# A change to a kernel

A Trainium2 kernel in Tile. Each change is traced through the code before it is run; then its result is given, and at the end why.

## The inputs

From the reference program:

~~~python
kernel_name = 'mk_adj_preln_d2_adj_256_6af9d3'
~~~

The reference program's inputs, by name, type and shape:

~~~text
x: float32 [128, 128, 256]
adj: float32 [128, 128, 128]
L0_gnn_weight: float32 [256, 256]
L0_gnn_bias: float32 [256]
L1_gnn_fc_w: float32 [256, 2048]
L1_gnn_fc_b: float32 [2048]
L1_gnn_q_w: float32 [256, 1]
L1_gnn_q_b: float32 [1]
L1_gnn_k_w: float32 [256, 1]
L1_gnn_k_b: float32 [1]
L1_gnn_fp_w: float32 [2048, 256]
L1_gnn_fp_b: float32 [256]
~~~

## The kernel

This version passes the check below. Lines that stand in the diff are not repeated here, as marked.

~~~python
from contextlib import ExitStack
import concourse.bass as bass
import concourse.tile as tile
from concourse import mybir
from concourse.bass import ts
# ... lines 6 to 11 stand in the diff
PSUM = bass.MemoryType.PSUM
P = 128
D = 256
NC = D // P
# ... lines 16 to 368 stand in the diff
~~~

## The check

Each version is built for the chip and then run in the instruction-level simulator with its race detector on. The run must end, and the outputs must be finite and agree with the reference within bounds. A version can fail by a data race, a semaphore race, a deadlock, NaN or inf, wrong values, a read of memory that it has not written, or a refusal by the build. The simulator fills memory that was never written with NaN and refuses most reads of bytes that still belong to an earlier tile. Tile gives a tile its slot at its first write; tiles of one tag take their slots in the order in which the code first writes them, while other ready work may be reordered; a deadlock over slots is found when the kernel is built. The race detector takes semaphore waits and drains, with what follows from them, as order. Queue order serves between TensorE's matmuls and transposes, except in the row-tile case below; on another engine it does not order a compute instruction's write after an earlier compute instruction's read, whatever the distance. It also counts as data races, when nothing orders them, two engines on one PSUM bank and 32-partition quadrant, reads included; two matmuls from different row tiles of one tiling mode into one bank and quadrant; and two Pool instructions in which different Q7 cores both read or both write the same 16 partitions, the cores being counted from each operand's start partition. A wait on an engine's compute instruction covers its earlier compute instructions. Most reads of SBUF or PSUM bytes last written under another tensor's name are refused, padding included.

## Change 1, to the kernel above

~~~diff
--- before.py
+++ after.py
@@ -6,6 +6,10 @@
 from concourse.masks import make_identity
 from concourse._compat import with_exitstack
 FP = mybir.dt.float32
+FPR = mybir.dt.float32r
+HP = mybir.dt.float16
+BF = mybir.dt.bfloat16
+I32 = mybir.dt.int32
 AF = mybir.ActivationFunctionType
 ALU = mybir.AluOpType
 AX = mybir.AxisListType
@@ -16,353 +20,635 @@
 H = 8
 HD = H * D
 GB = 4
-Q = 32
 NEG = -1000000000.0
 EPS = 1e-5
+W2 = 2 * (D + D + 2)
+PARTS = 3
+QK = 2 * H
+RG = QK * PARTS
+KR = 2 * RG
+H2_S = 2.0**11
+W_S = 2.0**13
+V_S = 2.0**-18
+AT_S = 2.0**15
+PERIOD = 9.6
+STEP = 0.001
+def _at(iteration, time):
+    return iteration * PERIOD + time
+GRAPH = {
+    "logits": _at(-2, 4.55),
+    "masked_0": _at(-2, 5.2),
+    "masked_1": _at(-2, 6.0),
+    "lowest": _at(-2, 7.0),
+    "leaky_0": _at(-2, 7.5),
+    "leaky_1": _at(-2, 8.8),
+    "exp_0": _at(-2, 8.2),
+    "exp_1": _at(-2, 8.6),
+    "exp_2": _at(-2, 9.0),
+    "exp_3": _at(-1, 0.0),
+    "exp_4": _at(-1, 0.4),
+    "exp_5": _at(-1, 0.8),
+    "exp_6": _at(-1, 1.9),
+    "exp_7": _at(-1, 2.3),
+    "inverse": _at(-1, 2.7),
+    "normalised": _at(-1, 3.0),
+    "a_hi": _at(-1, 4.9),
+    "a_lo": _at(-1, 5.9),
+    "a_turn": _at(-1, 8.3),
+    "v_0": _at(0, 0.0),
+    "v_hi_0": _at(0, 1.35),
+    "v_lo_0": _at(0, 1.9),
+    "v_1": _at(0, 1.3),
+    "v_hi_1": _at(0, 2.65),
+    "v_lo_1": _at(0, 3.2),
+    "v_2": _at(0, 5.0),
+    "v_hi_2": _at(0, 6.35),
+    "v_lo_2": _at(0, 6.9),
+    "v_3": _at(0, 6.3),
+    "v_hi_3": _at(0, 7.65),
+    "v_lo_3": _at(0, 8.2),
+    "attend_0": _at(1, 2.6),
+    "attend_1": _at(1, 7.6),
+    "z": _at(1, 9.1),
+}
+GROUP = {
+    "load_x": _at(-14, 0),
+    "load_adj": _at(-14, 0.1),
+    "stats0_01": _at(-13, 4.2),
+    "stats0_23": _at(-12, 4.2),
+    "norm0": _at(-12, 8.4),
+    "shift0": _at(-11, 0.1),
+    "relu0_01": _at(-11, 4.8),
+    "relu0_23": _at(-11, 6.9),
+    "bias": _at(-11, 8.4),
+    "ah_0": _at(-10, 3.9),
+    "ah_hi_0": _at(-10, 4.9),
+    "ah_lo_0": _at(-10, 5.4),
+    "ah_1": _at(-10, 8.9),
+    "ah_hi_1": _at(-9, 1.8),
+    "ah_lo_1": _at(-9, 2.3),
+    "layer0_0": _at(-8, 3.9),
+    "x1_0": _at(-8, 5.1),
+    "layer0_1": _at(-7, 3.9),
+    "x1_1": _at(-7, 5.1),
+    "mask": _at(-8, 8.4),
+    "stats1_01": _at(-7, 4.2),
+    "stats1_23": _at(-6, 4.2),
+    "norm1": _at(-6, 8.4),
+    "shift1": _at(-5, 0.1),
+    "relu1_01": _at(-5, 4.8),
+    "relu1_23": _at(-5, 6.9),
+    "h2_hi": _at(-4, 4.8),
+    "h2_lo": _at(-4, 5.8),
+    "h2_turn": _at(-4, 7.1),
+    "qk": _at(-3, 2.6),
+    "qk_sum": _at(-3, 3.8),
+    "qk_parts": _at(-3, 3.9),
+    "parts_turn": _at(-3, 8.9),
+    "sides": _at(-2, 1.6),
+    "spread_0": _at(-2, 1.7),
+    "spread_1": _at(-2, 5.9),
+    "bias1": _at(0, 8.4),
+    "squash": _at(6, 5.0),
+    "finish": _at(6, 8.4),
+}
+SETUP = _at(-4, 4.0)
 @with_exitstack
 def gnn_then_gat_kernel(
     ctx: ExitStack,
     tc: tile.TileContext,
     x: bass.AP,
     adj: bass.AP,
-    w0: bass.AP,
-    b0: bass.AP,
-    fc_w: bass.AP,
-    fc_b: bass.AP,
-    q_w: bass.AP,
-    q_b: bass.AP,
-    k_w: bass.AP,
-    k_b: bass.AP,
-    fp_w: bass.AP,
-    fp_b: bass.AP,
+    heads_w: bass.AP,
+    cols: bass.AP,
+    rows: bass.AP,
     out: bass.AP,
 ):
     nc = tc.nc
-    NG = x.shape[0] // GB
+    NG = x.shape[0]
+    NI = NG * GB
+    NK = HD // P
     const = ctx.enter_context(tc.tile_pool(name="const", bufs=1))
-    io = ctx.enter_context(tc.tile_pool(name="io", bufs=2))
+    gp = ctx.enter_context(tc.tile_pool(name="group", bufs=2))
+    at = ctx.enter_context(tc.tile_pool(name="graph", bufs=2))
+    small = ctx.enter_context(tc.tile_pool(name="small", bufs=3))
+    ps = ctx.enter_context(tc.tile_pool(name="ps", bufs=1, space=PSUM))
+    ctx.enter_context(tc.manual_schedule())
     ident = const.tile([P, P], FP, name="ident")
-    make_identity(nc, ident)
-    eps = const.tile([P, 1], FP, name="eps")
-    nc.vector.memset(eps, EPS)
-    w0_sb = const.tile([P, NC, D], FP, name="w0_sb")
-    nc.sync.dma_start(w0_sb, w0.rearrange("(c p) o -> p c o", p=P))
+    identb = const.tile([P, P], BF, name="identb")
+    mhalf = const.tile([P, GB], FP, name="mhalf")
+    cols_sb = const.tile([P, NC * D + NK], FP, name="cols")
     b0_bc = const.tile([P, D], FP, name="b0_bc")
-    nc.sync.dma_start(b0_bc, b0.partition_broadcast(P))
-    fpb_bc = const.tile([P, D], FP, name="fpb_bc")
-    nc.sync.dma_start(fpb_bc, fp_b.partition_broadcast(P))
-    wm = const.tile([P, NC, HD], FP, name="wm")
-    bm = const.tile([P, HD], FP, name="bm")
-    wqk = const.tile([P, NC, Q], FP, name="wqk")
-    nc.vector.memset(wqk, 0.0)
+    row = const.tile([1, D + 2], FP, name="row")
+    ones = const.tile([1, P], FP, name="ones")
+    w0h = const.tile([P, NC, D], FPR, name="w0h")
+    w0l = const.tile([P, NC, D], FPR, name="w0l")
+    wmh = const.tile([P, NC, HD], HP, name="wmh")
+    wml = const.tile([P, NC, HD], HP, name="wml")
+    wqh = const.tile([P, NC, QK], HP, name="wqh")
+    wql = const.tile([P, NC, QK], HP, name="wql")
+    cvec = const.tile([P, D], FP, name="cvec")
+    bqk = const.tile([P, QK], FP, name="bqk")
+    unscale_o = const.tile([P, 1], FP, name="unscale_o")
+    unscale_q = const.tile([P, 1], FP, name="unscale_q")
+    heads = const.tile([P, H], BF, name="heads")
     mq = const.tile([P, 1], FP, name="mq")
     mk = const.tile([P, 1], FP, name="mk")
-    lb = const.tile([P, 1], FP, name="lb")
-    rb = const.tile([P, 1], FP, name="rb")
-    heads = const.tile([P, H], FP, name="heads")
-    def load(g):
-        xg = io.tile([P, GB, D], FP, name="xg", tag="xg", bufs=3)
-        nc.sync.dma_start(xg, x[ts(g, GB)].rearrange("b n d -> n b d"))
-        ag = io.tile([P, GB, P], FP, name="ag", tag="ag", bufs=3)
-        nc.sync.dma_start(ag, adj[ts(g, GB)].rearrange("b n m -> n b m"))
-        return xg, ag
-    with tc.tile_pool(name="setup", bufs=1) as sp, tc.tile_pool(
-        name="setup_ps", bufs=2, space=PSUM
-    ) as spp:
-        NK = HD // P
-        fcw = sp.tile([P, NC, HD], FP, name="fcw")
-        nc.sync.dma_start(fcw, fc_w.rearrange("(c p) e -> p c e", p=P))
-        fpq = sp.tile([P, NK, D + 2], FP, name="fpq")
-        nc.sync.dma_start(fpq[:, :, 0:D], fp_w.rearrange("(k p) o -> p k o", p=P))
-        qk_col = sp.tile([P, NC, 2], FP, name="qk_col")
-        nc.sync.dma_start(qk_col[:, :, 0:1], q_w.rearrange("(c p) o -> p c o", p=P))
-        nc.sync.dma_start(qk_col[:, :, 1:2], k_w.rearrange("(c p) o -> p c o", p=P))
-        fcb = sp.tile([NK, P], FP, name="fcb")
-        nc.sync.dma_start(fcb, fc_b.rearrange("(k p) -> k p", p=P))
-        qkb = sp.tile([P, 2], FP, name="qkb")
-        nc.sync.dma_start(qkb[:, 0:1], q_b.partition_broadcast(P))
-        nc.sync.dma_start(qkb[:, 1:2], k_b.partition_broadcast(P))
-        for k in range(NK):
-            nc.gpsimd.tensor_copy(fpq[:, k, D : D + 2], qk_col[:, k % NC, :])
-        fcwT = sp.tile([P, NK, D], FP, name="fcwT")
-        for k2 in range(NK // 2):
-            tp = spp.tile([P, 2, NC, P], FP, name="tp", tag="tp")
-            for kk in range(2):
-                for c in range(NC):
-                    nc.tensor.transpose(tp[:, kk, c, :], fcw[:, c, ts(2 * k2 + kk, P)], ident)
-            nc.vector.tensor_copy(
-                fcwT[:, ts(k2, 2), :], tp.rearrange("p k c d -> p k (c d)")
-            )
+    mqg = const.tile([P, 2], FP, name="mqg")
+    mkg = const.tile([P, 2], FP, name="mkg")
+    def banks(name, tag, n=1, bufs=1, dtype=FP):
+        width = n * 2048 // mybir.dt.size(dtype)
+        return ps.tile([P, width], dtype, name=name, tag=tag, bufs=bufs)
+    def split_product(acc, pairs):
+        n = 3 * len(pairs)
+        i = 0
+        for (lh, ll), (rh, rl) in pairs:
+            for l, r in ((lh, rh), (lh, rl), (ll, rh)):
+                nc.tensor.matmul(acc, lhsT=l, rhs=r, start=(i == 0), stop=(i == n - 1))
+                i += 1
+    def row_constants():
+        make_identity(nc, ident)
+        nc.gpsimd.memset(mhalf, -0.5)
+        nc.gpsimd.memset(ones, 1.0)
+        nc.vector.tensor_copy(identb, ident)
+        sums = small.tile([P, H], FP, name="sums", tag="sums", bufs=1)
+        nc.vector.tensor_reduce(sums, ident.rearrange("p (g r) -> p r g", r=H), AX.X, ALU.add)
+        nc.vector.tensor_copy(heads, sums)
+        nc.vector.tensor_reduce(
+            mk, ident.rearrange("p (g t r) -> p t g r", t=2, r=H)[:, 1], AX.XY, ALU.add
+        )
+        nc.vector.tensor_scalar(mq, mk, -1.0, 1.0, ALU.mult, ALU.add)
+        half = small.tile([P, 2], FP, name="half", tag="half", bufs=1)
+        nc.vector.tensor_reduce(
+            half, ident[:, 0:KR].rearrange("p (t r) -> p t r", t=2), AX.X, ALU.add
+        )
+        nc.vector.tensor_scalar(mqg, half, mq, None, ALU.mult)
+        nc.vector.tensor_scalar(mkg, half, mk, None, ALU.mult)
+    def load_constants():
+        nc.sync.dma_start(cols_sb, cols)
+        nc.sync.dma_start(b0_bc, rows[0:D].partition_broadcast(P))
+        nc.sync.dma_start(row, rows[D : 2 * D + 2].unsqueeze(0))
+    def split_w0():
+        w0 = cols_sb[:, 0 : NC * D].rearrange("p (c o) -> p c o", c=NC)
+        nc.scalar.copy(w0h, w0)
+        nc.vector.tensor_tensor(w0l, w0, w0h.bitcast(FP), ALU.subtract)
+    fw = []
+    def load_weights():
+        for h in range(H):
+            t = at.tile(
+                [P, NC, W2 // NC], FP, name="fw", tag=("vh", "vl", "y", "y")[h % 4],
+                bufs=3 if h % 4 > 1 else 2,
+            )
+            nc.sync.dma_start(t, heads_w[h])
+            fw.append(t)
+    def prepare_weights():
+        wm = [
+            at.tile([P, 2, NC, D + 2], FP, name="wm", tag="aT", bufs=2)
+            if i < 2
+            else gp.tile([P, 2, NC, D + 2], FP, name="wm", tag="z", bufs=2)
+            for i in range(H // 2)
+        ]
+        gmh = small.tile([P, H * NC], FP, name="gmh", tag="gmh", bufs=1)
+        wq = const.tile([P, NC, QK], FP, name="wq")
         for h in range(H):
             for c in range(NC):
-                mp = spp.tile([P, D + 2], FP, name="mp", tag="mp")
+                mp = banks("mp", "v", bufs=3)[:, 0 : D + 2]
                 for kk in range(NC):
                     nc.tensor.matmul(
                         mp,
-                        lhsT=fcwT[:, NC * h + kk, ts(c, P)],
-                        rhs=fpq[:, NC * h + kk, :],
+                        lhsT=fw[h][:, kk, ts(c, P)],
+                        rhs=fw[h][:, kk, D : D + D + 2],
                         start=(kk == 0),
                         stop=(kk == NC - 1),
                     )
-                nc.scalar.copy(wm[:, c, ts(h, D)], mp[:, 0:D])
-                nc.vector.tensor_copy(wqk[:, c, h : h + 1], mp[:, D : D + 1])
-                nc.vector.tensor_copy(wqk[:, c, H + h : H + h + 1], mp[:, D + 1 : D + 2])
-        fcbT_ps = spp.tile([P, NK], FP, name="fcbT_ps", tag="tp")
-        nc.tensor.transpose(fcbT_ps, fcb, ident[0:NK, 0:NK])
-        fcbT = sp.tile([P, NK], FP, name="fcbT")
-        nc.vector.tensor_copy(fcbT, fcbT_ps)
-        fcb_bc = sp.tile([P, NK, P], FP, name="fcb_bc")
-        nc.vector.tensor_copy(fcb_bc, fcbT.unsqueeze(2).to_broadcast([P, NK, P]))
-        bqk = sp.tile([P, 2 * H], FP, name="bqk")
+                nc.scalar.copy(wm[h // 2][:, h % 2, c, :], mp)
+                i = NC * h + c
+                nc.vector.tensor_reduce(
+                    gmh[:, i : i + 1], mp[:, 0:D], AX.X, ALU.max, apply_absolute_value=True
+                )
+            nc.gpsimd.tensor_copy(
+                wq.rearrange("p c (t h) -> p c t h", t=2)[:, :, :, h],
+                wm[h // 2][:, h % 2, :, D : D + 2],
+            )
+        gm = small.tile([P, 2], FP, name="gm", tag="gm", bufs=1)
+        nc.vector.tensor_reduce(gm[:, 0:1], gmh, AX.X, ALU.max)
+        nc.vector.tensor_reduce(gm[:, 1:2], wq, AX.XY, ALU.max, apply_absolute_value=True)
+        gmb = small.tile([P, 2, P], FP, name="gmb", tag="gmb", bufs=1)
+        nc.vector.tensor_copy(gmb, gm.unsqueeze(2).to_broadcast([P, 2, P]))
+        gps = banks("gps", "p", bufs=2)[:, 0 : 2 * P].rearrange("p (t q) -> p t q", t=2)
+        for i in range(2):
+            nc.tensor.transpose(gps[:, i, :], gmb[:, i, :], ident)
+        top = small.tile([P, 2], FP, name="top", tag="top", bufs=1)
+        nc.vector.tensor_reduce(top, gps, AX.X, ALU.max)
+        nc.vector.tensor_scalar(top, top, 2.0**-100, 2.0**100, ALU.max, ALU.min)
+        nc.vector.tensor_scalar(
+            top.bitcast(I32), top.bitcast(I32), 0x7F800000, None, ALU.bitwise_and
+        )
+        scale = small.tile([P, 2], FP, name="scale", tag="scale", bufs=1)
+        nc.vector.reciprocal(scale, top)
+        nc.vector.tensor_scalar(scale, scale, W_S, None, ALU.mult)
+        nc.scalar.activation(wqh, wq, AF.Copy, scale=scale[:, 1:2])
+        nc.vector.scalar_tensor_tensor(wql, wq, scale[:, 1:2], wqh, ALU.mult, ALU.subtract)
+        nc.vector.tensor_scalar(unscale_q, top[:, 1:2], 1.0 / (W_S * H2_S), None, ALU.mult)
+        for i in range(H // 2):
+            w = wm[i].rearrange("p h c o -> p c h o")[:, :, :, 0:D]
+            hi = wmh[:, :, ts(i, 2 * D)].rearrange("p c (h o) -> p c h o", h=2)
+            lo = wml[:, :, ts(i, 2 * D)].rearrange("p c (h o) -> p c h o", h=2)
+            for c in range(NC):
+                nc.scalar.activation(hi[:, c], w[:, c], AF.Copy, scale=scale[:, 0:1])
+                nc.vector.scalar_tensor_tensor(
+                    lo[:, c], w[:, c], scale[:, 0:1], hi[:, c], ALU.mult, ALU.subtract
+                )
+        nc.vector.tensor_scalar(
+            unscale_o, top[:, 0:1], 1.0 / (W_S * V_S * AT_S), None, ALU.mult
+        )
+    def prepare_biases():
+        fcbT = cols_sb[:, NC * D : NC * D + NK]
+        sums = banks("sums_ps", "o")
+        sums_qk = sums[0:1, D : D + QK].rearrange("p (h t) -> p t h", t=2)
         for h in range(H):
-            bp = spp.tile([P, D + 2], FP, name="bp", tag="mp")
-            for kk in range(NC):
-                nc.tensor.matmul(
-                    bp,
-                    lhsT=fcb_bc[:, NC * h + kk, :],
-                    rhs=fpq[:, NC * h + kk, :],
-                    start=(kk == 0),
-                    stop=(kk == NC - 1),
-                )
-            nc.scalar.copy(bm[:, ts(h, D)], bp[:, 0:D])
-            nc.vector.tensor_scalar(bqk[:, h : h + 1], bp[:, D : D + 1], qkb[:, 0:1], None, ALU.add)
-            nc.vector.tensor_scalar(
-                bqk[:, H + h : H + h + 1], bp[:, D + 1 : D + 2], qkb[:, 1:2], None, ALU.add
-            )
-        rows = sp.tile([P, Q], FP, name="rows")
-        nc.vector.tensor_reduce(
-            rows, ident.rearrange("p (g r) -> p r g", r=Q), AX.X, ALU.add
-        )
-        nc.vector.tensor_reduce(mq, rows[:, 0:H], AX.X, ALU.add)
-        nc.vector.tensor_reduce(mk, rows[:, H : 2 * H], AX.X, ALU.add)
-        nc.vector.tensor_tensor(heads, rows[:, 0:H], rows[:, H : 2 * H], ALU.add)
-        sel = sp.tile([P, 2 * H], FP, name="sel")
-        nc.vector.tensor_tensor(sel, rows[:, 0 : 2 * H], bqk, ALU.mult)
-        bias = sp.tile([P, 1], FP, name="bias")
-        nc.vector.tensor_reduce(bias, sel, AX.X, ALU.add)
-        nc.vector.scalar_tensor_tensor(lb, bias, mq, mk, ALU.mult, ALU.add)
-        nc.vector.scalar_tensor_tensor(rb, bias, mk, mq, ALU.mult, ALU.add)
-    gp = ctx.enter_context(tc.tile_pool(name="group", bufs=2))
-    at = ctx.enter_context(tc.tile_pool(name="attention", bufs=2))
-    small = ctx.enter_context(tc.tile_pool(name="small", bufs=3))
-    ps_l = ctx.enter_context(tc.tile_pool(name="ps_l", bufs=1, space=PSUM))
-    ps_m = ctx.enter_context(tc.tile_pool(name="ps_m", bufs=3, space=PSUM))
-    ps_t = ctx.enter_context(tc.tile_pool(name="ps_t", bufs=2, space=PSUM))
-    ps_o = ctx.enter_context(tc.tile_pool(name="ps_o", bufs=1, space=PSUM))
-    def norm_relu(src, dst):
-        st = small.tile([P, GB, 6], FP, name="st", tag="st")
-        mv = small.tile([P, GB, 2], FP, name="mv", tag="mv")
-        for b in range(GB):
-            nc.vector.bn_stats(st[:, b, :], src[:, b, :])
-            nc.vector.bn_aggr(mv[:, b, :], st[:, b, :])
-        rstd = small.tile([P, GB], FP, name="rstd", tag="rstd")
-        nc.scalar.activation(rstd, mv[:, :, 1], AF.Sqrt, bias=eps)
-        nc.vector.reciprocal(rstd, rstd)
-        for b in range(GB):
-            nc.vector.tensor_scalar(
-                dst[:, b, :], src[:, b, :], mv[:, b, 0:1], 0.0, ALU.subtract, ALU.max
-            )
-            nc.scalar.activation(
-                dst[:, b, :], dst[:, b, :], AF.Copy, scale=rstd[:, b : b + 1]
-            )
-    def pre_a(g):
-        s = {}
-        s["xg"], s["ag"] = load(g)
-        s["h"] = gp.tile([P, GB, D], FP, name="h", tag="h")
-        norm_relu(s["xg"], s["h"])
-        nc.gpsimd.tensor_tensor(
-            s["xg"], s["xg"], b0_bc.unsqueeze(1).to_broadcast([P, GB, D]), ALU.add
-        )
-        tp = ps_m.tile([P, GB, P], FP, name="adj_ps", tag="m")
-        for b in range(GB):
-            nc.tensor.transpose(tp[:, b, :], s["ag"][:, b, :], ident)
-        s["adjT"] = gp.tile([P, GB, P], FP, name="adjT", tag="adjT")
-        nc.scalar.copy(s["adjT"], tp)
-        s["mask"] = gp.tile([P, GB, P], FP, name="mask", tag="mask")
-        nc.gpsimd.tensor_scalar(s["mask"], s["ag"], -1.0, -NEG, ALU.add, ALU.mult)
-        return s
-    def pre_b1(s):
-        s["ahT"] = gp.tile([P, GB, NC, P], FP, name="ahT", tag="ahT")
-        for b2 in range(GB // 2):
-            pp = ps_m.tile([P, 2, NC, P], FP, name="ah_ps", tag="m")
-            for bb in range(2):
-                b = 2 * b2 + bb
-                for c in range(NC):
-                    nc.tensor.matmul(
-                        pp[:, bb, c, :],
-                        lhsT=s["h"][:, b, ts(c, P)],
-                        rhs=s["adjT"][:, b, :],
-                        start=True,
-                        stop=True,
-                    )
-            nc.scalar.copy(s["ahT"][:, ts(b2, 2)], pp)
-    def pre_b2(s):
-        s["x1"] = gp.tile([P, GB, D], FP, name="x1", tag="x1")
-        for b2 in range(GB // 2):
-            op = ps_m.tile([P, 2, D], FP, name="x1_ps", tag="m")
-            for bb in range(2):
-                for c in range(NC):
-                    nc.tensor.matmul(
-                        op[:, bb, :],
-                        lhsT=s["ahT"][:, 2 * b2 + bb, c, :],
-                        rhs=w0_sb[:, c, :],
-                        start=(c == 0),
-                        stop=(c == NC - 1),
-                    )
-            nc.vector.tensor_tensor(
-                s["x1"][:, ts(b2, 2), :], op, s["xg"][:, ts(b2, 2), :], ALU.add
-            )
-        s["h2"] = gp.tile([P, GB, D], FP, name="h2", tag="h2")
-        norm_relu(s["x1"], s["h2"])
-    def pre_c1(s):
-        s["h2T"] = gp.tile([P, GB, NC, P], FP, name="h2T", tag="h2T")
-        for b2 in range(GB // 2):
-            tp = ps_m.tile([P, 2, NC, P], FP, name="h2T_ps", tag="m")
-            for bb in range(2):
-                for c in range(NC):
-                    nc.tensor.transpose(
-                        tp[:, bb, c, :], s["h2"][:, 2 * b2 + bb, ts(c, P)], ident
-                    )
-            nc.scalar.copy(s["h2T"][:, ts(b2, 2)], tp)
-        nc.gpsimd.tensor_tensor(
-            s["h2"], s["h2"], fpb_bc.unsqueeze(1).to_broadcast([P, GB, D]), ALU.add
-        )
-    def pre_c2(s):
-        qk = ps_m.tile([P, P], FP, name="qk_ps", tag="m")
-        for b in range(GB):
             for c in range(NC):
                 nc.tensor.matmul(
-                    qk[ts(b, Q), :],
-                    lhsT=wqk[:, c, :],
-                    rhs=s["h2T"][:, b, c, :],
+                    sums[0:1, D + 2 * h : D + 2 * h + 2],
+                    lhsT=fcbT[:, NC * h + c : NC * h + c + 1],
+                    rhs=fw[h][:, c, 2 * D : 2 * D + 2],
                     start=(c == 0),
                     stop=(c == NC - 1),
                 )
-        s["left"] = gp.tile([P, P], FP, name="left", tag="left")
-        nc.vector.tensor_scalar(s["left"], qk, mq, lb, ALU.mult, ALU.add)
-        kr = small.tile([P, P], FP, name="kr", tag="kr")
-        nc.vector.tensor_scalar(kr, qk, mk, rb, ALU.mult, ALU.add)
-        s["right"] = gp.tile([P, H, P], FP, name="right", tag="right")
+        for k in range(NK):
+            nc.tensor.matmul(
+                sums[0:1, 0:D],
+                lhsT=fcbT[:, k : k + 1],
+                rhs=fw[k // NC][:, k % NC, D : 2 * D],
+                start=(k == 0),
+                stop=(k == NK - 1),
+            )
+        total = small.tile([1, D + QK], FP, name="biases", tag="biases", bufs=1)
+        nc.vector.tensor_tensor(total[:, 0:D], sums[0:1, 0:D], row[:, 0:D], ALU.add)
+        nc.vector.tensor_scalar(total[:, 0:D], total[:, 0:D], H2_S, None, ALU.mult)
+        nc.vector.tensor_tensor(
+            total[:, D : D + QK].rearrange("p (t h) -> p t h", t=2),
+            sums_qk,
+            row[:, D : D + 2].unsqueeze(2).to_broadcast([1, 2, H]),
+            ALU.add,
+        )
+        bc = banks("bc_ps", "p", bufs=2)[:, 0 : D + QK]
+        nc.tensor.matmul(bc, lhsT=ones, rhs=total, start=True, stop=True)
+        nc.vector.tensor_copy(cvec, bc[:, 0:D])
+        nc.vector.tensor_copy(bqk, bc[:, D : D + QK])
+    def load_x(s):
+        s["xb"] = gp.tile([P, GB, D], FP, name="xb", tag="xb", bufs=3)
+        nc.sync.dma_start(s["xb"], x[s["g"]])
+    def load_adj(s):
+        s["adj"] = gp.tile([P, 2, GB, P], FP, name="adj", tag="adj", bufs=3)
+        nc.sync.dma_start(s["adj"], adj[s["g"]])
+    def stats(s, layer, bs):
+        key = f"mv{layer}"
+        if key not in s:
+            s[key] = small.tile([P, GB, 2], FP, name=key, tag=key)
+        src = s["x1"] if layer else s["xb"]
+        for b in bs:
+            st = small.tile([P, 6], FP, name="st", tag="st", bufs=4)
+            nc.vector.bn_stats(st, src[:, b, :])
+            nc.vector.bn_aggr(s[key][:, b, :], st)
+    def norm(s, layer):
+        scale = H2_S if layer else 1.0
+        r = small.tile([P, GB], FP, name="rstd", tag=f"rstd{layer}")
+        nc.gpsimd.tensor_scalar(r, s[f"mv{layer}"][:, :, 1], EPS, scale**-2, ALU.add, ALU.mult)
+        nc.gpsimd.tensor_tensor(r, r, mhalf, ALU.pow)
+        s[f"rstd{layer}"] = r
+    def shift(s, layer):
+        s["nmr"] = small.tile([P, GB], FP, name="nmr", tag=f"nmr{layer}")
+        nc.vector.scalar_tensor_tensor(
+            s["nmr"], s[f"mv{layer}"][:, :, 0], -1.0, s[f"rstd{layer}"], ALU.mult, ALU.mult
+        )
+    def relu(s, layer, bs):
+        key = "h2" if layer else "h"
+        if key not in s:
+            s[key] = gp.tile([P, GB, D], FP, name=key, tag=key, bufs=3 if layer else 1)
+        src = s["x1"] if layer else s["xb"]
+        for b in bs:
+            nc.scalar.activation(
+                s[key][:, b, :],
+                src[:, b, :],
+                AF.Relu,
+                bias=s["nmr"][:, b : b + 1],
+                scale=s[f"rstd{layer}"][:, b : b + 1],
+            )
+    def mask(s):
+        s["mask"] = gp.tile([P, GB, P], FP, name="mask", tag="mask", bufs=3)
+        nc.gpsimd.tensor_scalar(s["mask"], s["adj"][:, 0], -1.0, -NEG, ALU.add, ALU.mult)
+    def add_b0(s):
         nc.gpsimd.tensor_tensor(
-            s["right"],
-            heads.unsqueeze(2).to_broadcast([P, H, P]),
-            kr.unsqueeze(1).to_broadcast([P, H, P]),
+            s["xb"], s["xb"], b0_bc.unsqueeze(1).to_broadcast([P, GB, D]), ALU.add
+        )
+    def adj_h(s, b2):
+        s["ah"] = banks("ah_ps", "p", bufs=2).rearrange("p (b c n) -> p b c n", b=2, c=NC)
+        for bb in range(2):
+            for c in range(NC):
+                nc.tensor.matmul(
+                    s["ah"][:, bb, c, :],
+                    lhsT=s["h"][:, 2 * b2 + bb, ts(c, P)],
+                    rhs=s["adj"][:, 1, 2 * b2 + bb, :],
+                    start=True,
+                    stop=True,
+                )
+    def keep_ah_hi(s, b2):
+        s["ahh", b2] = gp.tile([P, 2, NC, P], FPR, name="ahh", tag="ahh", bufs=2)
+        nc.scalar.copy(s["ahh", b2], s["ah"])
+    def keep_ah_lo(s, b2):
+        s["ahl", b2] = gp.tile([P, 2, NC, P], FPR, name="ahl", tag="ahl", bufs=2)
+        nc.vector.tensor_tensor(
+            s["ahl", b2], s["ah"], s["ahh", b2].bitcast(FP), ALU.subtract
+        )
+    def layer0(s, b2):
+        s["x1_ps"] = banks("x1_ps", "p", bufs=2).rearrange("p (b d) -> p b d", b=2)
+        hi, lo = s["ahh", b2], s["ahl", b2]
+        for bb in range(2):
+            split_product(
+                s["x1_ps"][:, bb, :],
+                [
+                    ((hi[:, bb, c, :], lo[:, bb, c, :]), (w0h[:, c, :], w0l[:, c, :]))
+                    for c in range(NC)
+                ],
+            )
+    def keep_x1(s, b2):
+        if "x1" not in s:
+            s["x1"] = gp.tile([P, GB, D], FP, name="x1", tag="x1", bufs=4)
+        nc.vector.tensor_tensor(
+            s["x1"][:, ts(b2, 2), :], s["x1_ps"], s["xb"][:, ts(b2, 2), :], ALU.add
+        )
+    def h2_hi(s):
+        s["h2s"] = gp.tile([P, 2, GB, D], HP, name="h2s", tag="h2s", bufs=1)
+        nc.scalar.copy(s["h2s"][:, 0], s["h2"])
+    def h2_lo(s):
+        nc.vector.tensor_tensor(s["h2s"][:, 1], s["h2"], s["h2s"][:, 0], ALU.subtract)
+    def turn_h2(s):
+        s["h2T"] = gp.tile([P, 2, GB, NC, P], HP, name="h2T", tag="h2T", bufs=3)
+        nc.sync.dma_start(
+            s["h2T"].rearrange("p t b c n -> p (t b c) n"),
+            s["h2s"].rearrange("p t b d -> p (t b d)"),
+            transpose=True,
+        )
+    def h2_parts(s, b, c):
+        return s["h2T"][:, 0, b, c, :], s["h2T"][:, 1, b, c, :]
+    def add_cvec(s):
+        nc.gpsimd.tensor_tensor(
+            s["h2"], s["h2"], cvec.unsqueeze(1).to_broadcast([P, GB, D]), ALU.add
+        )
+    def qk_product(s):
+        s["qk_ps"] = banks("qk_ps", "p", bufs=2)[:, 0 : GB * QK].rearrange(
+            "p (b r) -> p b r", b=GB
+        )
+        for b in range(GB):
+            split_product(
+                s["qk_ps"][:, b, :],
+                [(h2_parts(s, b, c), (wqh[:, c, :], wql[:, c, :])) for c in range(NC)],
+            )
+    def qk_sum(s):
+        s["qk"] = small.tile([P, GB, QK], FP, name="qk", tag="qk")
+        nc.vector.scalar_tensor_tensor(
+            s["qk"], s["qk_ps"], unscale_q, bqk.unsqueeze(1).to_broadcast([P, GB, QK]),
+            ALU.mult, ALU.add,
+        )
+    def qk_parts(s):
+        r = s["qk"]
+        s["parts"] = small.tile([P, GB, PARTS, QK], BF, name="parts", tag="parts", bufs=2)
+        for n in range(PARTS):
+            part = s["parts"][:, :, n, :]
+            nc.gpsimd.tensor_copy(part, r)
+            if n < PARTS - 1:
+                rest = small.tile([P, GB, QK], FP, name="qk", tag="qk")
+                nc.gpsimd.tensor_tensor(rest, r, part, ALU.subtract)
+                r = rest
+    def turn_parts(s):
+        s["parts_ps"] = banks("parts_ps", "p", bufs=2, dtype=BF)[:, 0 : 2 * P].rearrange(
+            "p (t n) -> p t n", t=2
+        )
+        parts = s["parts"].rearrange("p (t b) n r -> p t (b n r)", b=2)
+        for t in range(2):
+            nc.tensor.transpose(s["parts_ps"][0:KR, t, :], parts[:, t, :], identb)
+    def sides(s):
+        parts = s["parts_ps"][0:KR]
+        s["kr"] = small.tile([P, 2, P], BF, name="kr", tag="kr", bufs=2)
+        nc.scalar.activation(s["kr"][0:KR], parts, AF.Identity, scale=mk[0:KR], bias=mq[0:KR])
+        s["left"] = gp.tile([P, 2, 2, P], BF, name="left", tag="left", bufs=2)
+        for b in range(2):
+            nc.scalar.activation(
+                s["left"][0:KR, b], parts, AF.Identity,
+                scale=mqg[0:KR, b : b + 1], bias=mkg[0:KR, b : b + 1],
+            )
+    def spread(s, t):
+        if t == 0:
+            s["right"] = gp.tile([P, 2, H, P], BF, name="right", tag="right", bufs=2)
+        nc.gpsimd.tensor_tensor(
+            s["right"][0:KR, t],
+            heads[0:KR].unsqueeze(2).to_broadcast([KR, H, P]),
+            s["kr"][0:KR, t].unsqueeze(1).to_broadcast([KR, H, P]),
             ALU.mult,
         )
-    def softmax(s, b):
-        lp = ps_l.tile([P, H, P], FP, name="logits", tag="l")
+    def squash(s, bs):
+        z = s["z"][:, bs[0] : bs[-1] + 1]
+        nc.scalar.activation(z, z, AF.Tanh, scale=0.5 / H2_S)
+    def finish(s, bs):
+        z = s["z"][:, bs[0] : bs[-1] + 1]
+        nc.gpsimd.tensor_scalar(z, z, 0.5, 0.5, ALU.mult, ALU.add)
+        nc.gpsimd.tensor_tensor(z, z, s["x1"][:, bs[0] : bs[-1] + 1], ALU.add)
+        nc.sync.dma_start(out[s["g"]][:, bs[0] : bs[-1] + 1], z)
+    def logits(d):
+        s, b = d["s"], d["b"]
+        lp = banks("logits", "l", n=2).rearrange("p (h m) -> p h m", m=P)
         for half in range(2):
             hs = ts(half, H // 2)
             nc.tensor.matmul(
                 lp[:, hs, :],
-                lhsT=s["left"][ts(b, Q), :],
-                rhs=s["right"][ts(b, Q), hs, :],
+                lhsT=s["left"][0:KR, b % 2, b // 2, :],
+                rhs=s["right"][0:KR, b // 2, hs, :],
                 start=True,
                 stop=True,
             )
-        a = at.tile([P, H, P], FP, name="attn", tag="attn", bufs=3)
-        nc.vector.tensor_tensor(
-            a, lp, s["mask"][:, b, :].unsqueeze(1).to_broadcast([P, H, P]), ALU.add
-        )
-        nc.vector.scalar_tensor_tensor(a, a, 0.01, a, ALU.mult, ALU.max)
-        nmax = small.tile([P, H], FP, name="nmax", tag="nmax")
-        nc.vector.tensor_reduce(nmax, a, AX.X, ALU.max, negate=True)
-        total = small.tile([P, H], FP, name="total", tag="total")
-        for h in range(H):
-            nc.scalar.activation(
-                a[:, h, :], a[:, h, :], AF.Exp,
-                bias=nmax[:, h : h + 1], accum_out=total[:, h : h + 1],
-            )
-        nc.vector.reciprocal(total, total)
-        nc.gpsimd.tensor_tensor(a, a, total.unsqueeze(2).to_broadcast([P, H, P]), ALU.mult)
-        return a
-    def values(s, b, vt, blocks):
-        for n in blocks:
-            vp = ps_m.tile([P, 512], FP, name="v_ps", tag="m")
-            for c in range(NC):
+        d["logits"] = lp
+    def masked(d, half):
+        if half == 0:
+            d["y"] = at.tile([P, H, P], FP, name="y", tag="y", bufs=3)
+            d["mx"] = small.tile([P, H], FP, name="mx", tag="mx")
+        for h in range(half * H // 2, (half + 1) * H // 2):
+            nc.vector.tensor_tensor_reduce(
+                d["y"][:, h, :], d["logits"][:, h, :], d["s"]["mask"][:, d["b"], :],
+                op0=ALU.add, op1=ALU.max, scale=1.0, scalar=-3.0e38,
+                accum_out=d["mx"][:, h : h + 1],
+            )
+    def lowest(d):
+        mx = d["mx"]
+        nc.vector.tensor_scalar(mx, mx, -1.0, None, ALU.mult)
+        d["nmx"] = small.tile([P, H], FP, name="nmx", tag="nmx")
+        nc.vector.scalar_tensor_tensor(d["nmx"], mx, 0.01, mx, ALU.mult, ALU.min)
+        d["total"] = small.tile([P, H], FP, name="total", tag="total")
+    def leaky(d, half):
+        y = d["y"][:, ts(half, H // 2), :]
+        nc.vector.scalar_tensor_tensor(y, y, 0.01, y, ALU.mult, ALU.max)
+    def exp(d, h):
+        y = d["y"][:, h, :]
+        nc.scalar.activation(
+            y, y, AF.Exp, bias=d["nmx"][:, h : h + 1], accum_out=d["total"][:, h : h + 1]
+        )
+    def inverse(d):
+        nc.vector.tensor_scalar(d["total"], d["total"], 1.0 / AT_S, None, ALU.mult)
+        nc.vector.reciprocal(d["total"], d["total"])
+    def normalised(d):
+        nc.gpsimd.tensor_tensor(
+            d["y"], d["y"], d["total"].unsqueeze(2).to_broadcast([P, H, P]), ALU.mult
+        )
+    def a_hi(d):
+        d["a"] = at.tile([P, 2, H, P], HP, name="a", tag="a", bufs=2)
+        nc.scalar.copy(d["a"][:, 0], d["y"])
+    def a_lo(d):
+        nc.gpsimd.tensor_tensor(d["a"][:, 1], d["y"], d["a"][:, 0], ALU.subtract)
+    def turn_a(d):
+        d["aT"] = at.tile([P, 2, H, P], HP, name="aT", tag="aT", bufs=2)
+        nc.sync.dma_start(
+            d["aT"].rearrange("p t h n -> p (t h) n"),
+            d["a"].rearrange("p t h n -> p (t h n)"),
+            transpose=True,
+        )
+    def values(d, n):
+        vp = banks("v_ps", "v", bufs=3)
+        split_product(
+            vp,
+            [
+                (h2_parts(d["s"], d["b"], c), (wmh[:, c, ts(n, 512)], wml[:, c, ts(n, 512)]))
+                for c in range(NC)
+            ],
+        )
+        d["vp", n] = vp
+    def v_hi(d, n):
+        if n == 0:
+            for name in ("vh", "vl"):
+                d[name] = at.tile([P, HD], HP, name=name, tag=name, bufs=2)
+        nc.scalar.activation(d["vh"][:, ts(n, 512)], d["vp", n], AF.Copy, scale=V_S)
+    def v_lo(d, n):
+        nc.vector.scalar_tensor_tensor(
+            d["vl"][:, ts(n, 512)], d["vp", n], V_S, d["vh"][:, ts(n, 512)],
+            ALU.mult, ALU.subtract,
+        )
+    def attend(d, half):
+        if half == 0:
+            d["o"] = banks("o_ps", "o")[:, 0:D]
+        for h in range(half * H // 2, (half + 1) * H // 2):
+            ah, al = d["aT"][:, 0, h, :], d["aT"][:, 1, h, :]
+            vh, vl = d["vh"][:, ts(h, D)], d["vl"][:, ts(h, D)]
+            for i, (l, r) in enumerate(((ah, vh), (ah, vl), (al, vh))):
                 nc.tensor.matmul(
-                    vp,
-                    lhsT=s["h2T"][:, b, c, :],
-                    rhs=wm[:, c, ts(n, 512)],
-                    start=(c == 0),
-                    stop=(c == NC - 1),
+                    d["o"],
+                    lhsT=l,
+                    rhs=r,
+                    start=(h == 0 and i == 0),
+                    stop=(h == H - 1 and i == 2),
                 )
-            nc.vector.tensor_tensor(vt[:, ts(n, 512)], vp, bm[:, ts(n, 512)], ALU.add)
-    def attend(s, b, vt, a):
-        aT = at.tile([P, H, P], FP, name="attnT", tag="attnT")
-        for half in range(2):
-            tp = ps_t.tile([P, H // 2, P], FP, name="attnT_ps", tag="t")
-            for hh in range(H // 2):
-                nc.tensor.transpose(tp[:, hh, :], a[:, half * (H // 2) + hh, :], ident)
-            nc.scalar.copy(aT[:, ts(half, H // 2), :], tp)
-        op = ps_o.tile([P, D], FP, name="o_ps", tag="o")
-        for h in range(H):
-            nc.tensor.matmul(
-                op, lhsT=aT[:, h, :], rhs=vt[:, ts(h, D)], start=(h == 0), stop=(h == H - 1)
-            )
-        nc.vector.tensor_tensor(s["z"][:, b, :], op, s["h2"][:, b, :], ALU.add)
-    def finish(s, g):
-        nc.scalar.activation(s["z"], s["z"], AF.Sigmoid)
-        nc.gpsimd.tensor_tensor(s["z"], s["z"], s["x1"], ALU.add)
-        nc.sync.dma_start(out[ts(g, GB)].rearrange("b n d -> n b d"), s["z"])
-    cur = pre_a(0)
-    pre_b1(cur)
-    pre_b2(cur)
-    pre_c1(cur)
-    pre_c2(cur)
-    a = softmax(cur, 0)
-    last = None
-    for g in range(NG):
-        more = g + 1 < NG
-        nxt = None
-        cur["z"] = gp.tile([P, GB, D], FP, name="z", tag="z")
-        for b in range(GB):
-            vt = at.tile([P, HD], FP, name="v", tag="v")
-            a_next = None
-            if b < GB - 1:
-                a_next = softmax(cur, b + 1)
-            if more and b == 0:
-                nxt = pre_a(g + 1)
-            if more and b == 1:
-                pre_b1(nxt)
-            if more and b == 2:
-                pre_c1(nxt)
-            values(cur, b, vt, range(0, 2))
-            if more and b == 1:
-                pre_b2(nxt)
-            if more and b == 2:
-                pre_c2(nxt)
-            if b == 1 and last is not None:
-                finish(last, g - 1)
-            if b == GB - 1 and more:
-                a_next = softmax(nxt, 0)
-            values(cur, b, vt, range(2, 4))
-            attend(cur, b, vt, a)
-            a = a_next
-        last, cur = cur, nxt
-    finish(last, NG - 1)
-_INS = [
-    "x", "adj", "L0_gnn_weight", "L0_gnn_bias", "L1_gnn_fc_w", "L1_gnn_fc_b", "L1_gnn_q_w",
-    "L1_gnn_q_b", "L1_gnn_k_w", "L1_gnn_k_b", "L1_gnn_fp_w", "L1_gnn_fp_b",
-]
-_OUTS = [((128, 128, 256), "float32")]
+    def keep_z(d):
+        s, b = d["s"], d["b"]
+        if b == 0:
+            s["z"] = gp.tile([P, GB, D], FP, name="z", tag="z", bufs=2)
+        nc.vector.scalar_tensor_tensor(
+            s["z"][:, b, :], d["o"], unscale_o, s["h2"][:, b, :], ALU.mult, ALU.add
+        )
+    GRAPH_WORK = {
+        "logits": (logits,), "masked_0": (masked, 0), "masked_1": (masked, 1),
+        "lowest": (lowest,), "leaky_0": (leaky, 0), "leaky_1": (leaky, 1),
+        "inverse": (inverse,), "normalised": (normalised,), "a_hi": (a_hi,), "a_lo": (a_lo,),
+        "a_turn": (turn_a,), "attend_0": (attend, 0), "attend_1": (attend, 1), "z": (keep_z,),
+        **{f"exp_{h}": (exp, h) for h in range(H)},
+        **{f"v_{n}": (values, n) for n in range(4)},
+        **{f"v_hi_{n}": (v_hi, n) for n in range(4)},
+        **{f"v_lo_{n}": (v_lo, n) for n in range(4)},
+    }
+    ALL = range(GB)
+    GROUP_WORK = {
+        "load_x": (load_x,), "load_adj": (load_adj,), "mask": (mask,), "bias": (add_b0,),
+        "stats0_01": (stats, 0, (0, 1)), "stats0_23": (stats, 0, (2, 3)), "norm0": (norm, 0),
+        "shift0": (shift, 0), "relu0_01": (relu, 0, (0, 1)), "relu0_23": (relu, 0, (2, 3)),
+        "stats1_01": (stats, 1, (0, 1)), "stats1_23": (stats, 1, (2, 3)), "norm1": (norm, 1),
+        "shift1": (shift, 1), "relu1_01": (relu, 1, (0, 1)), "relu1_23": (relu, 1, (2, 3)),
+        "ah_0": (adj_h, 0), "ah_hi_0": (keep_ah_hi, 0), "ah_lo_0": (keep_ah_lo, 0),
+        "ah_1": (adj_h, 1), "ah_hi_1": (keep_ah_hi, 1), "ah_lo_1": (keep_ah_lo, 1),
+        "layer0_0": (layer0, 0), "x1_0": (keep_x1, 0), "layer0_1": (layer0, 1),
+        "x1_1": (keep_x1, 1), "h2_hi": (h2_hi,), "h2_lo": (h2_lo,), "h2_turn": (turn_h2,),
+        "bias1": (add_cvec,), "qk": (qk_product,), "qk_sum": (qk_sum,), "qk_parts": (qk_parts,),
+        "parts_turn": (turn_parts,), "sides": (sides,), "spread_0": (spread, 0),
+        "spread_1": (spread, 1), "squash": (squash, ALL), "finish": (finish, ALL),
+    }
+    plan = []
+    def put(time, work, *args):
+        plan.append((time, len(plan), work, args))
+    groups = [{"g": g} for g in range(NG)]
+    graphs = [{"s": groups[i // GB], "b": i % GB} for i in range(NI)]
+    start = GROUP["load_x"]
+    put(start - 1, row_constants)
+    put(start + 0.2, load_constants)
+    put(start + 0.3, load_weights)
+    put(start + 0.4, split_w0)
+    put(SETUP, prepare_weights)
+    put(SETUP, prepare_biases)
+    for g, s in enumerate(groups):
+        last = g == NG - 1
+        for name, (work, *args) in GROUP_WORK.items():
+            if not (last and name in ("squash", "finish")):
+                put(GB * g * PERIOD + GROUP[name], work, s, *args)
+    for i, d in enumerate(graphs):
+        for name, (work, *args) in GRAPH_WORK.items():
+            put(i * PERIOD + GRAPH[name], work, d, *args)
+        if d["s"] is groups[-1]:
+            time = i * PERIOD + GRAPH["z"]
+            put(time, squash, d["s"], (d["b"],))
+            put(time, finish, d["s"], (d["b"],))
+    for _, _, work, args in sorted(plan, key=lambda p: p[:2]):
+        work(*args)
+def _layout(inputs):
+    import numpy as np
+    a = {n: np.asarray(v) for n, v in inputs.items()}
+    ng = a["x"].shape[0] // GB
+    adj = a["adj"].reshape(ng, GB, P, P)
+    qk_w = np.concatenate([a["L1_gnn_q_w"], a["L1_gnn_k_w"]], axis=1).reshape(1, NC, P, 2)
+    heads_w = np.concatenate(
+        [
+            a["L1_gnn_fc_w"].T.reshape(H, NC, P, D),
+            a["L1_gnn_fp_w"].reshape(H, NC, P, D),
+            np.broadcast_to(qk_w, (H, NC, P, 2)),
+        ],
+        axis=3,
+    )
+    arrays = {
+        "x": a["x"].reshape(ng, GB, P, D).transpose(0, 2, 1, 3),
+        "adj": np.stack([adj.transpose(0, 2, 1, 3), adj.transpose(0, 3, 1, 2)], axis=2),
+        "heads_w": heads_w.transpose(0, 2, 1, 3),
+        "cols": np.concatenate(
+            [
+                a["L0_gnn_weight"].reshape(NC, P, D).transpose(1, 0, 2).reshape(P, NC * D),
+                a["L1_gnn_fc_b"].reshape(HD // P, P).T,
+            ],
+            axis=1,
+        ),
+        "rows": np.concatenate(
+            [a["L0_gnn_bias"], a["L1_gnn_fp_b"], a["L1_gnn_q_b"], a["L1_gnn_k_b"]]
+        ),
+    }
+    return {n: np.ascontiguousarray(v) for n, v in arrays.items()}
 def kernel(**inputs):
-    import numpy as _np
     import concourse.bacc as _bacc
     import concourse.tile as _tile
+    import numpy as _np
     from concourse import mybir as _mybir
     from concourse.bass_utils import run_bass_kernel_spmd as _run
     nc = _bacc.Bacc("TRN2", target_bir_lowering=False, num_devices=1)
     arrays, args = {}, []
-    for name in _INS:
-        a = _np.ascontiguousarray(inputs[name])
-        arrays[f"in_{name}_dram"] = a
-        args.append(nc.dram_tensor(f"in_{name}_dram", a.shape, _mybir.dt.from_np(a.dtype), kind="ExternalInput").ap())
-    for i, (shape, dtype) in enumerate(_OUTS):
-        dt = _mybir.dt.from_np(_np.dtype(dtype))
-        args.append(nc.dram_tensor(f"out_{i}_dram", shape, dt, kind="ExternalOutput").ap())
+    for name, v in _layout(inputs).items():
+        arrays[f"in_{name}_dram"] = v
+        dt = _mybir.dt.from_np(v.dtype)
+        args.append(nc.dram_tensor(f"in_{name}_dram", v.shape, dt, kind="ExternalInput").ap())
+    shape = arrays["in_x_dram"].shape
+    args.append(nc.dram_tensor("out_0_dram", shape, _mybir.dt.float32, kind="ExternalOutput").ap())
     with _tile.TileContext(nc) as tc:
         gnn_then_gat_kernel(tc, *args)
     r = _run(nc, [arrays], core_ids=[0])
-    got = tuple(r.results[0][f"out_{i}_dram"] for i in range(len(_OUTS)))
-    return got[0]
+    out = r.results[0]["out_0_dram"]
+    return _np.ascontiguousarray(out.transpose(0, 2, 1, 3)).reshape(shape[0] * GB, P, D)
~~~

### Trace

1. The diff in order.
   - Constants: adds `FPR`, `HP`, `BF`, `I32`, scale factors, and the time tables `GRAPH`, `GROUP` and `SETUP`.
   - Signature: the weights arrive as `heads_w`, `cols` and `rows`; `x` and `adj` come regrouped by the host.
   - Pools: `const` (1), `group` (2), `graph` (2), `small` (3) and a PSUM pool with tags `v`, `p`, `o`, `l`; `tc.manual_schedule()` is entered.
   - Setup: `row_constants`, `load_constants`, `split_w0`, `load_weights` (tags `vh`, `vl`, `y`), `prepare_weights` (tags `aT`, `z`) and `prepare_biases`.
   - Group work: statistics, relu, adjacency product, split layer 0, DMA transpose `h2T`, query/key parts, `left` and `right`.
   - Graph work: logits, masked max, exp, split attention, DMA transpose `aT`, values, attend, `z`.
   - Plan: every piece is put at a time, sorted and called; `_layout` and `kernel` are rewritten.

2. PSUM space. `banks("logits", "l", n=2)` takes two banks, `v` has `bufs=3`, `p` has `bufs=2`, and `o` has one. That is 2+3+2+1 = 8 banks of 2 KiB. The BF16 `parts_ps` has width 2048/2 = 1024 elements, again one bank. The sum fits exactly.

3. SBUF space.
   - `const` is about 27 KiB: `wmh` and `wml` are 8192 bytes each, `w0h` and `w0l` 2048 each, and `cols_sb` 2112.
   - `group` is 12288 for each of `xb`, `adj`, `h2` and `h2T`, plus 16384 for `x1`, 8192 for `right` and about 8256 for `z`, with the smaller tags on top. That makes about 104 KiB.
   - `graph` is about 44 KiB and `small` about 6 KiB.
   - The total is near 182 KiB, against about 208 KiB usable by the Trainium skill's SBUF page. Space closes.

4. Host shapes. `heads_w` is `(H, NC, P, 256+256+2)` transposed to `(H, P, NC, 514)`. `W2 = 2*(256+256+2) = 1028`, and `W2 // NC = 514`, so each `fw` tile `[128, 2, 514]` matches `heads_w[h]`. `cols` has 512+16 columns, as `cols_sb` does. `rows` holds 256+256+1+1, and `rows[D : 2 * D + 2]` has the 258 of `row`. Shapes agree.

5. Slots of `load_weights`. The line is `tag=("vh", "vl", "y", "y")[h % 4], bufs=3 if h % 4 > 1 else 2`. By hand over h:
   - h=0 takes `vh` slot 0.
   - h=1 takes `vl` slot 0.
   - h=2 takes `y` slot 0.
   - h=3 takes `y` slot 1.
   - h=4 takes `vh` slot 1.
   - h=5 takes `vl` slot 1.
   - h=6 takes `y` slot 2.
   - h=7 is a fourth `y` tile, while `y` has three slots.

   Does h=7 find a free slot? Its first write, `nc.sync.dma_start(t, heads_w[h])`, needs the slot of `fw[2]`, the oldest `y` tile. So the question becomes when `fw[2]` is released.

6. Readers of `fw[2]`. `prepare_weights` reads `fw[h][:, kk, ts(c, P)]` for h=0 to 7 in order; if those were the only reads, `fw[2]` would be free after its h=2 matmuls and `fw[7]` could load in time. But `prepare_biases`, put at the same `SETUP` and after it in plan order, reads every weight tile twice more. The first loop is `rhs=fw[h][:, c, 2 * D : 2 * D + 2]` for h=0 to 7. The second is `rhs=fw[k // NC][:, k % NC, D : 2 * D]` for k=0 to 15. With NC=2, `fw[2]` is read at k=4 and k=5. A release depends on all accessors of the tile, so `fw[2]` holds its slot until the k=5 matmul.

7. Can the k=5 matmul run before `fw[7]` is loaded? On TensorE the code places, in this order: the `mp` matmuls of h=7, which read `fw[7]`; the first bias loop at h=7, which reads `fw[7]` again; and only then k=4 and k=5. The Trainium skill's TensorE page states that matmuls start and complete in program order, and that only weight loads are pulled ahead. The schedule is manual, and the plan sorts by time and then by insertion. Hence `fw[7]`'s DMA waits for the release of `fw[2]`, that release waits for k=5, k=5 stands behind h=7's matmuls, and those wait for `fw[7]`'s DMA.

8. Could another order of matmuls break the cycle? The `sums` columns are separate groups in one tile. However, `prepare_biases` comes after `prepare_weights` in the code, and the manual schedule prints no mechanism that would reverse them. Nor could the `y` tag be served elsewhere: a tag's slots are its own, and the later `masked` tile declares `tag="y", bufs=3` as well. The cycle stands.

9. Effect on the SP queue. The DMA of h=7 is issued at start+0.3. Other SP DMAs, such as the group-1 `load_x` at `_at(-10, 0)` and `h2_turn` at `_at(-4, 7.1)`, come after it on that queue and stand behind its wait. Nothing among them releases `fw[2]`.

10. Other setup tiles. The `wm` tiles use `aT` for i=0,1 and `z` for i=2,3, two in two slots each; the fourth-tile problem does not recur. The tag `qk` has three buffers, and `qk_parts` creates two `rest` tiles after `qk`, three in all; for its slot a later `qk_sum` waits on earlier Pool work. Those close.

11. Operand legality, briefly. Pool work has no PSUM operand: `add_b0`, `norm`, `qk_parts` and `spread` all use SBUF. Both `FPR` matmul operands are written by ScalarE or VectorE as `FPR`. The DMA transposes are issued from SP with fp16 into SBUF, on one stream. In `sums`, one `start` after another clears bits of finished groups only, leaving their data. Nothing here is met ahead of the slot cycle on the printed lines.

12. Weighing. The only firm fault is four `y` weight tiles in three slots, with `fw[2]` held by `prepare_biases` past the first use of `fw[7]`. It does not depend on timing, since the wait is circular on the written order. A slot deadlock is found while the kernel is built, before any value could be compared, so the forecast is a deadlock.

Verdict before the run: it deadlocks (chance of passing: 4 in 100).

### Result

The version deadlocked.

~~~text
DeadlockException: Deadlock detected!
Tile fw_131 (needed by I-132, InstDMACopy from kernel.py::202) is waiting for a slot of tag 'y' of pool 'graph' (bufs=3); all of that tag's slots are held by fw_121, fw_123, fw_129.
If the tiles on a line above must be live at the same time, raise bufs= for their tag or give some of them another tag.
  line 650, in kernel: with _tile.TileContext(nc) as tc:
~~~

## Trying a fix

Steps 5 to 8 found this: fw_131 is the h=7 tile, and fw_121, fw_123 and fw_129 are those of h=2, 3 and 6. Tag `a` has two slots, idle until `a_hi`; giving it h=3 and h=7 leaves `y` two weight tiles.

~~~diff
--- before.py
+++ after.py
@@ -197,6 +197,6 @@
         for h in range(H):
             t = at.tile(
-                [P, NC, W2 // NC], FP, name="fw", tag=("vh", "vl", "y", "y")[h % 4],
-                bufs=3 if h % 4 > 1 else 2,
+                [P, NC, W2 // NC], FP, name="fw", tag=("vh", "vl", "y", "a")[h % 4],
+                bufs=3 if h % 4 == 2 else 2,
             )
             nc.sync.dma_start(t, heads_w[h])
~~~

All eight weight tiles now fit at once: two each in `vh`, `vl`, `y` and `a`. The first `a_hi` stands at -4.7, long after `SETUP` at -34.4, so its slots are free by then. The slot of `a` grows from 4096 to 4128 bytes, little against 182 KiB. The other tags' lifetimes stay below their counts. A race or wrong values behind the deadlock remain possible. Chance of passing: 85 in 100.

The patched version passed the check.

The run confirms that with h=3 and h=7 on `a` the build ends and the outputs pass; the patched version was not run on a chip. The patch cures the fault for the check: at most two weight tiles share a tag. In `vh`, `vl` and `a` two tiles fill both slots, so the count is met there; it does not stay below, as the try puts it for the other tags. It gives up no part of the change, only a few bytes per slot of `a`. Four slots for `y`, set in `load_weights` and in `masked`, would be another place, at about 4 KiB more; that was not run.

## Why change 1 failed

The rule, from the check's slot statement and the message: tiles of one tag that live together may not outnumber its slots. Each `fw` tile lives until its last read in `prepare_biases`, so all eight live together. Before the change the setup weights stood in `fcw` and `fpq`, one tile each, under their own names in the pool `setup`; no list of tiles shared a tag's slots.

On a chip. The build stops while the instructions are being ordered, so no program exists and nothing reaches a chip.

The trace in hindsight. Step 5 decided it, and steps 6 and 7 hold: they supply the late readers that keep every slot taken. Step 6's aside, that `fw[7]` could load in time without `prepare_biases`, was not run and is doubtful. On SP the group-1 `load_x`, at -96, stands behind that DMA at -134.1, as step 9 says. The group-1 `adj_h` matmuls, first at -53.7, need that data and stand on TensorE ahead of all of `prepare_weights` at -34.4. Step 8 leans on how `tc.manual_schedule()` orders work, which is not printed; both runs are consistent with it.

To carry over. When a loop makes tiles that outlive their trip, as here with setup weights in tags borrowed from later work, list the tag for every trip and compare the tiles live until their last reader with that tag's `bufs`, especially when the loads stand ahead of all readers in a manual order.
